# A change to a kernel

A Trainium2 kernel in Tile for eight cores. Each change is traced through the code before it is run; then its result is given, and at the end why.

## The inputs

From the reference program:

~~~python
kernel_name = 'mk_adj_preln_d2_adj_r2_608ef7'
_drawn_inputs = setup_float32
def setup_float32(seed: int=0):
    np.random.seed(seed)
    _w = jnp.asarray
    def _rec_inputs():
        import jax
        import jax.numpy as jnp
        _gk = jax.random.key(0)
        x = -0.0002928 + 1 * jax.random.normal(jax.random.fold_in(_gk, 1), (4096, 256), jnp.float32)
        _a = jax.random.bernoulli(jax.random.fold_in(_gk, 2), 0.000976562, (4096, 4096))
        _a = jnp.logical_or(_a, jnp.swapaxes(_a, -1, -2))
        _a = jnp.logical_or(_a, jnp.eye(4096, dtype=bool))
        _af = _a.astype(jnp.float32)
        adj = _af
        return (x, adj)
    x, adj = _rec_inputs()
    def _L0_gnn_setup():
        import jax, jax.numpy as jnp
        import numpy as np
        N = 4096
        D = 256
        L = 2
        NEG_SLOPE = 0.01
        def _gat_layer(x, W, adj):
            proj = x @ W
            Wh, Ws = jnp.split(proj, 2, axis=-1)
            scores = Wh @ Ws.T
            a = jax.nn.softmax(scores, axis=-1) * adj
            out = a @ Wh
            out = out + x
            return jax.nn.leaky_relu(out, NEG_SLOPE)
        key = jax.random.key(0)
        k1, k2, k3 = jax.random.split(key, 3)
        inputs = jax.random.normal(k1, (N, D), dtype=jnp.float32)
        adj = jax.random.randint(k2, (N, N), 0, 2).astype(jnp.float32)
        W_stack = jax.random.normal(k3, (L, D, 2 * D), dtype=jnp.float32) * (1.0 / np.sqrt(D))
        return {'inputs': inputs, 'adj': adj, 'W_stack': W_stack}
    _L0_gnn_all = _L0_gnn_setup()
    _L0_gnn_in = {k: v for k, v in _L0_gnn_all.items() if k in ('W_stack',)}
    del _L0_gnn_all
    def _L1_gnn_setup():
        import jax, jax.numpy as jnp
        import numpy as np
        N = 4096
        IN_C = 256
        OUT_C = 256
        key = jax.random.key(0)
        k1, k2, k3 = jax.random.split(key, 3)
        adj_matrix = jax.random.uniform(k1, (N, N), dtype=jnp.float32)
        x = jax.random.uniform(k2, (N, IN_C), dtype=jnp.float32)
        weight = jax.random.uniform(k3, (IN_C, OUT_C), dtype=jnp.float32) / 4 - 0.125
        return {'x': x, 'adj_matrix': adj_matrix, 'weight': weight}
    _L1_gnn_all = _L1_gnn_setup()
    _L1_gnn_in = {k: v for k, v in _L1_gnn_all.items() if k in ('weight',)}
    del _L1_gnn_all
    return {'x': x, 'adj': adj, 'L0_gnn_W_stack': _L0_gnn_in['W_stack'], 'L1_gnn_weight': _L1_gnn_in['weight']}
def setup_float32(seed=0):
    import zlib
    import numpy as np
    out = dict(_drawn_inputs(seed))
    spreads = {}
    factors = {'L0_gnn_W_stack': 3.848}
    for name, (base, spread) in spreads.items():
        noise = np.random.default_rng([zlib.crc32(name.encode()), seed]).standard_normal(out[name].shape)
        drawn = base * np.exp(spread * noise) if base else spread * noise
        out[name] = jnp.asarray(drawn.astype(out[name].dtype))
    for name, factor in factors.items():
        out[name] = (out[name] * factor).astype(out[name].dtype)
    return out
def setup_inputs():
    return {k: jnp.asarray(v).astype(jnp.bfloat16) for k, v in setup_float32(0).items()}
~~~

## The kernel

This version passes the check below.

~~~python
from contextlib import ExitStack
import concourse.bass as bass
import concourse.tile as tile
from concourse import mybir
BF = mybir.dt.bfloat16
HF = mybir.dt.float16
F32 = mybir.dt.float32
AF = mybir.ActivationFunctionType
ALU = mybir.AluOpType
AX = mybir.AxisListType
ET = mybir.EngineType
N, D, R, T = 4096, 256, 8, 4
P = 128
EPS = 1e-5
SLOPE = 0.01
def input_shard_spec():
    rows = (("core_a", "core_b", "hbm"), None)
    return {"x": rows, "adj": rows}
def kernel(tc, ins, outs):
    nc = tc.nc
    out = outs[0]
    with ExitStack() as es_:
        pool = lambda name, bufs: es_.enter_context(tc.sbuf_pool(name=name, bufs=bufs))
        pspool = lambda name, bufs: es_.enter_context(tc.psum_pool(name=name, bufs=bufs))
        const, keep, work, ework = pool("const", 1), pool("keep", 1), pool("work", 2), pool("ework", 3)
        adjp, small, snd_p = pool("adjp", 3), pool("small", 3), pool("snd_p", 3)
        ps_s, ps_t, ps_o = pspool("ps_s", 2), pspool("ps_t", 2), pspool("ps_o", 2)
        kv = [[keep.tile([P, R, 512], HF, name=f"kv{l}_{c}") for c in range(T)] for l in range(2)]
        gg = [keep.tile([P, R, D], HF, name=f"gg{c}") for c in range(T)]
        og = [keep.tile([P, R, D], BF, name=f"og{c}") for c in range(T)]
        cc = es_.enter_context(tc.collective(
            replica_groups=[list(range(R))], shared_outs=[a[:] for a in (*kv[0], *kv[1], *gg, *og)], sems=16,
        ))
        es_.enter_context(tc.manual_schedule(engines={ET.PE, ET.DVE, ET.Activation, ET.Pool, ET.SP}))
        nc.scalar.preload_act_table_set("natural_log_exp_and_others")
        x0 = keep.tile([P, T, D], BF, name="x0")
        nc.sync.dma_start(out=x0[:], in_=ins["x"].rearrange("(t p) d -> p t d", p=P))
        wst = [const.tile([P, 2, 512], BF, name=f"wst{l}") for l in range(2)]
        wv = ins["L0_gnn_W_stack"].rearrange("l (k p) e -> l p k e", p=P)
        nc.sync.dma_start(out=wst[0][:], in_=wv[0])
        adj = [None] * T
        def load_adj(t):
            adj[t] = adjp.tile([P, N], BF, name="adj")
            (nc.sync if t == 0 else nc.gpsimd).dma_start(out=adj[t][:], in_=ins["adj"][t * P:(t + 1) * P, :])
        load_adj(0)
        zw = const.tile([P, 512], BF, name="zw")
        nc.vector.memset(zw[:], 0.0)
        ident = const.tile([P, P], BF, name="ident")
        nc.gpsimd.memset(ident[:], 0.0)
        nc.gpsimd.affine_select(
            out=ident[:], in_=ident[:], compare_op=ALU.not_equal, fill=1.0, base=0,
            pattern=[[-1, P]], channel_multiplier=1,
        )
        identh = const.tile([P, P], HF, name="identh")
        nc.vector.tensor_copy(identh[:], ident[:])
        eps_t = const.tile([P, 1], F32, name="eps_t")
        nc.vector.memset(eps_t[:], EPS)
        warm = ps_o.tile([P, 512], F32, name="o")
        for _ in range(9):
            nc.tensor.matmul(warm[:], zw[:, 0:P], zw[:], start=True, stop=True)
        at = [[keep.tile([P, R, P], BF, name=f"at{t}_{c}") for c in range(T)] for t in range(T)]
        resid = [[keep.tile([P, D], HF, name=f"res{l}_{t}") for t in range(T)] for l in range(2)]
        xr = [keep.tile([P, D], F32, name=f"xr{t}") for t in range(T)]
        qt = [[keep.tile([P, 2, P], HF, name=f"qt{l}_{t}") for t in range(T)] for l in range(2)]
        gown = [keep.tile([P, D], HF, name=f"gown{t}") for t in range(T)]
        dinv = keep.tile([P, T], F32, name="dinv")
        ldinv = keep.tile([P, T], F32, name="ldinv")
        deg = keep.tile([P, T], F32, name="deg")
        def bcast(dst, src, sem):
            inc = cc.remote_dma_broadcast_einops(dst[:], src[:], remote_sem=cc.sems[sem], repeat="R p f -> S p R f")
            cc.wait_inc(cc.sems[sem], inc, acquire=[dst[:]])
        def proj_a(l, t):
            tp = ps_o.tile([P, 2, P], HF, name="o")
            for k in range(2):
                nc.tensor.transpose(tp[:, k, :], resid[l][t][:, k * P:(k + 1) * P], identh[:])
            hT = work.tile([P, 2, P], HF, name="hT")
            nc.scalar.activation(out=hT[:], in_=tp[:], func=AF.Copy)
            return hT
        def proj_b(l, t, hT):
            pj = ps_o.tile([P, 512], F32, name="o")
            for k in range(2):
                nc.tensor.matmul(pj[:, 0:D], hT[:, k, :], wst[l][:, k, 0:D], start=k == 0, stop=k == 1)
            for m in range(2):
                for k in range(2):
                    nc.tensor.matmul(
                        pj[:, D + m * P:D + (m + 1) * P], wst[l][:, k, D + m * P:D + (m + 1) * P], hT[:, k, :],
                        start=k == 0, stop=k == 1,
                    )
            snd = snd_p.tile([P, 512], HF, name="snd")
            nc.scalar.activation(out=snd[:], in_=pj[:], func=AF.Copy)
            bcast(kv[l][t], snd, l * T + t)
            return snd
        def proj_c(l, t, snd):
            tq = ps_o.tile([P, 2, P], HF, name="o")
            for k in range(2):
                nc.tensor.transpose(tq[:, k, :], snd[:, k * P:(k + 1) * P], identh[:])
            nc.scalar.activation(out=qt[l][t][:], in_=tq[:], func=AF.Copy)
        def adj_tr(t, c):
            tp = ps_t.tile([P, R, P], BF, name="tp")
            for r in range(R):
                o = r * 512 + c * P
                nc.tensor.transpose(tp[:, r, :], adj[t][:, o:o + P], ident[:])
            nc.scalar.activation(out=at[t][c][:], in_=tp[:], func=AF.Copy)
        mv = small.tile([P, T, 2], F32, name="mv0")
        lv = small.tile([P, T], F32, name="lv0")
        sc = small.tile([P, T], F32, name="sc0")
        for t in range(T):
            bst = small.tile([P, 6], F32, name="ln_st")
            nc.vector.bn_stats(out=bst[:], in_=x0[:, t, :])
            nc.vector.bn_aggr(out=mv[:, t, :], in_=bst[:])
        cent = [work.tile([P, D], F32, name="f32p" if t % 2 else "f32w") for t in range(T)]
        for a, b in ((0, 1), (1, T)):
            nc.scalar.activation(out=lv[:, a:b], in_=mv[:, a:b, 1], func=AF.Ln, bias=eps_t[:])
            nc.scalar.activation(out=sc[:, a:b], in_=lv[:, a:b], func=AF.Exp, scale=-0.5)
        for t in range(T):
            nc.vector.tensor_scalar(
                out=cent[t][:], in0=x0[:, t, :], scalar1=mv[:, t, 0:1], scalar2=0.0, op0=ALU.subtract, op1=ALU.max
            )
            nc.vector.tensor_scalar(out=resid[0][t][:], in0=cent[t][:], scalar1=sc[:, t:t + 1], scalar2=None, op0=ALU.mult)
        snds = []
        hT = proj_a(0, 0)
        for t in range(T):
            nxt = proj_a(0, t + 1) if t + 1 < T else None
            snds.append(proj_b(0, t, hT))
            hT = nxt
        for t in range(T):
            proj_c(0, t, snds[t])
            adj_tr(0, t)
        nc.gpsimd.dma_start(out=wst[1][:], in_=wv[1])
        load_adj(1)
        wg = const.tile([P, 2, D], BF, name="wg")
        nc.gpsimd.dma_start(out=wg[:], in_=ins["L1_gnn_weight"].rearrange("(k p) e -> p k e", p=P))
        load_adj(2)
        def degree_ops(t):
            da = work.tile([P, D], F32, name="da")
            yield lambda: nc.gpsimd.tensor_tensor(out=da[:], in0=adj[t][:, 0:D], in1=adj[t][:, D:2 * D], op=ALU.add)
            for b in range(2, N // D):
                yield lambda b=b: nc.gpsimd.tensor_tensor(out=da[:], in0=da[:], in1=adj[t][:, b * D:(b + 1) * D], op=ALU.add)
            yield lambda: nc.vector.reduce_sum(deg[:, t:t + 1], da[:], axis=AX.X)
        st = {}
        def s_stage(l, t, c):
            s = ps_s.tile([P, 1024], F32, name="s")
            if (l, t) not in st:
                st[l, t] = dict(nm=small.tile([P, T], F32, name="nm"), ls=small.tile([P, T], F32, name="ls"), obs=[], n=0, np=0)
            d = st[l, t]
            i = d["n"]
            d["n"] += 1
            nm = d["nm"]
            hm = small.tile([P, 2], F32, name="hm")
            for h in range(2):
                for k in range(2):
                    nc.tensor.matmul(
                        s[:, h * 512:(h + 1) * 512], qt[l][t][:, k, :],
                        kv[l][c][:, h * 4:(h + 1) * 4, D + k * P:D + (k + 1) * P], start=k == 0, stop=k == 1,
                    )
                nc.vector.reduce_max(hm[:, h:h + 1], s[:, h * 512:(h + 1) * 512], axis=AX.X, negate=True)
            nc.vector.tensor_tensor(out=nm[:, i:i + 1], in0=hm[:, 0:1], in1=hm[:, 1:2], op=ALU.min)
            e = ework.tile([P, 1024], HF, name="e")
            nc.scalar.activation(out=e[:], in_=s[:], func=AF.Exp, bias=nm[:, i:i + 1], accum_out=d["ls"][:, i:i + 1])
            return e
        def t_stage(l, t, c, e):
            tp = ps_t.tile([P, R, P], HF, name="tp")
            for r in range(R):
                nc.tensor.transpose(tp[:, r, :], e[:, r * P:(r + 1) * P], identh[:])
            pt = ework.tile([P, R, P], HF, name="pt")
            nc.vector.tensor_tensor(out=pt[:], in0=tp[:], in1=at[t][c][:], op=ALU.mult)
            return pt
        def o_stage(l, t, c, pt):
            o = ps_o.tile([P, D], F32, name="o")
            for r in range(R):
                nc.tensor.matmul(o[:], pt[:, r, :], kv[l][c][:, r, 0:D], start=r == 0, stop=r == R - 1)
            obs = st[l, t]["obs"]
            if len(obs) < T - 1:
                ob = work.tile([P, D], F32, name=f"ob{len(obs)}")
                nc.scalar.activation(out=ob[:], in_=o[:], func=AF.Copy)
                obs.append(ob)
                return None
            return o
        def weights_a(l, t):
            d = st[l, t]
            d["nmin"] = small.tile([P, 1], F32, name="nmin")
            nc.vector.tensor_reduce(out=d["nmin"][:], in_=d["nm"][:], axis=AX.X, op=ALU.min)
            d["w"] = small.tile([P, T], F32, name="w")
            nc.scalar.activation(out=d["w"][:], in_=d["nm"][:], func=AF.Exp, scale=-1.0, bias=d["nmin"][:])
        def weights_b(l, t):
            d = st[l, t]
            junk = small.tile([P, T], F32, name="junk")
            lt = small.tile([P, 1], F32, name="lt")
            nc.vector.scalar_tensor_tensor(
                out=junk[:], in0=d["w"][:], scalar=1.0, in1=d["ls"][:],
                op0=ALU.mult, op1=ALU.mult, accum_out=lt[:],
            )
            rl = small.tile([P, 1], F32, name="rl")
            nc.vector.reciprocal(rl[:], lt[:])
            wl = small.tile([P, T], F32, name="wl")
            nc.vector.tensor_scalar(out=wl[:], in0=d["w"][:], scalar1=rl[:], scalar2=None, op0=ALU.mult)
            d["wl"] = wl
            d["acc"] = resid[l][t]
        def partial(l, t):
            d = st[l, t]
            for i in range(d["np"], len(d["obs"])):
                ob = d["obs"][i]
                d["np"] += 1
                na = work.tile([P, D], F32, name="f32w")
                nc.gpsimd.tensor_scalar(out=ob[:], in0=ob[:], scalar1=d["wl"][:, i:i + 1], scalar2=0.0, op0=ALU.mult, op1=ALU.add)
                nc.gpsimd.tensor_tensor(out=na[:], in0=ob[:], in1=d["acc"][:], op=ALU.add)
                d["acc"] = na
        def finish(l, t, o):
            d = st[l, t]
            pre = work.tile([P, D], F32, name="f32p")
            nc.vector.scalar_tensor_tensor(
                out=pre[:], in0=o[:], scalar=d["wl"][:, T - 1:T], in1=d["acc"][:], op0=ALU.mult, op1=ALU.add
            )
            if l == 0:
                nc.vector.scalar_tensor_tensor(out=resid[1][t][:], in0=pre[:], scalar=SLOPE, in1=pre[:], op0=ALU.mult, op1=ALU.max)
                return
            xo = work.tile([P, D], F32, name="f32p")
            nc.vector.scalar_tensor_tensor(out=xo[:], in0=pre[:], scalar=SLOPE, in1=pre[:], op0=ALU.mult, op1=ALU.max)
            nc.vector.tensor_tensor(out=xr[t][:], in0=xo[:], in1=x0[:, t, :], op=ALU.add)
            bst = small.tile([P, 6], F32, name="ln_st")
            nc.vector.bn_stats(out=bst[:], in_=xr[t][:])
            mv = small.tile([P, 2], F32, name="g_mv")
            nc.vector.bn_aggr(out=mv[:], in_=bst[:])
            lv = small.tile([P, 1], F32, name="g_lv")
            nc.scalar.activation(out=lv[:], in_=mv[:, 1:2], func=AF.Ln, bias=eps_t[:])
            sc = small.tile([P, 1], F32, name="g_sc")
            nc.scalar.activation(out=sc[:], in_=lv[:], func=AF.Exp, scale=-0.5, bias=ldinv[:, t:t + 1])
            d["g"] = (mv, sc)
        def finish_g(t):
            mv, sc = st[1, t]["g"]
            nb = small.tile([P, 1], F32, name="g_nb")
            nc.vector.scalar_tensor_tensor(out=nb[:], in0=mv[:, 0:1], scalar=-1.0, in1=sc[:], op0=ALU.mult, op1=ALU.mult)
            nc.scalar.activation(out=gown[t][:], in_=xr[t][:], func=AF.Relu, scale=sc[:], bias=nb[:])
            bcast(gg[t], gown[t], 8 + t)
        items = [(0, t, c) for t in range(T) for c in range(T)]
        items += [(1, *a) for a in ((0, 0), (0, 1), (0, 2), (1, 0), (1, 1), (0, 3), (1, 2), (1, 3))]
        items += [(1, t, c) for t in (2, 3) for c in range(T)]
        last_of = {(l, t): max(n for n, i in enumerate(items) if i[:2] == (l, t)) for l in range(2) for t in range(T)}
        zt = [None, None]
        def z_own(pr):
            z = zt[pr] = ps_s.tile([P, 2, 2, P], F32, name="s")
            for q in range(2):
                for m in range(2):
                    nc.tensor.matmul(
                        z[:, q, m, :], gown[pr * 2 + q][:, m * P:(m + 1) * P],
                        identh[:], start=q == 0 and m == 0, stop=False, skip_group_check=True,
                    )
        def z_part(t, c):
            z = zt[t // 2]
            for r in range(R):
                for m in range(2):
                    nc.tensor.matmul(
                        z[:, t % 2, m, :], gg[c][:, r, m * P:(m + 1) * P], at[t][c][:, r, :],
                        start=False, stop=False, skip_group_check=True,
                    )
        def z_fin(t):
            zb = work.tile([P, 2, P], HF, name="zb")
            nc.vector.tensor_copy(zb[:], zt[t // 2][:, t % 2])
            po = ps_o.tile([P, D], F32, name="o")
            for k in range(2):
                nc.tensor.matmul(po[:], zb[:, k, :], wg[:, k, :], start=k == 0, stop=k == 1)
            rl = work.tile([P, D], F32, name="f32w")
            nc.scalar.activation(out=rl[:], in_=po[:], func=AF.Relu, scale=dinv[:, t:t + 1])
            fo = work.tile([P, D], BF, name="fo")
            nc.vector.tensor_tensor(out=fo[:], in0=rl[:], in1=xr[t][:], op=ALU.add)
            bcast(og[t], fo, 12 + t)
            nc.sync.dma_start(out=out.rearrange("(r t p) d -> t p r d", r=R, t=T)[t], in_=og[t][:])
        dq = [op for t in range(T) for op in degree_ops(t)]
        NI = len(items)
        es, pts = {}, {}
        pend_a, pend_b, pend_c, pend_g = [], [], [], []
        es[0] = s_stage(*items[0])
        for n in range(NI + 2):
            prev = n - 2
            lt_prev = items[prev][:2] if prev >= 0 and last_of[items[prev][:2]] == prev else None
            lt_cur = items[n][:2] if n < NI and last_of[items[n][:2]] == n else None
            if n == 6:
                load_adj(3)
            if lt_cur:
                weights_a(*lt_cur)
            if n + 1 < NI:
                es[n + 1] = s_stage(*items[n + 1])
            if pend_a:
                l_, t_ = pend_a.pop(0)
                pend_b.append((l_, t_, proj_a(l_, t_)))
            elif pend_c:
                proj_c(*pend_c.pop(0))
            if pend_g:
                finish_g(pend_g.pop(0))
            if lt_cur:
                weights_b(*lt_cur)
            if prev >= 0:
                o = o_stage(*items[prev], pts.pop(prev))
                if lt_cur:
                    partial(*lt_cur)
                if items[n - 1:n] and last_of[items[n - 1][:2]] == n - 1:
                    partial(*items[n - 1][:2])
                if o is not None:
                    finish(*lt_prev, o)
                    if lt_prev[0] == 0:
                        pend_a.append((1, lt_prev[1]))
                    else:
                        pend_g.append(lt_prev[1])
            if n < NI:
                pts[n] = t_stage(*items[n], es.pop(n))
            if pend_b:
                l_, t_, hT_ = pend_b.pop(0)
                pend_c.append((l_, t_, proj_b(l_, t_, hT_)))
            if 4 <= n + 2 < 16:
                adj_tr(*items[n + 2][1:])
            for _ in range(5):
                if dq and n >= 1:
                    dq.pop(0)()
            if n == 18:
                d1 = small.tile([P, T], F32, name="d1")
                nc.scalar.activation(out=d1[:], in_=deg[:], func=AF.Ln, bias=1.0)
                nc.scalar.activation(out=dinv[:], in_=d1[:], func=AF.Exp, scale=-0.5)
                nc.vector.tensor_scalar(out=ldinv[:], in0=d1[:], scalar1=-0.5, scalar2=None, op0=ALU.mult)
        finish_g(pend_g.pop(0))
        z_own(0)
        for t in range(2):
            for c in range(3):
                z_part(t, c)
        z_part(0, 3)
        z_own(1)
        z_part(1, 3)
        z_fin(0)
        z_part(2, 0)
        z_fin(1)
        for c in range(1, 4):
            z_part(2, c)
        z_part(3, 0)
        z_fin(2)
        for c in range(1, 4):
            z_part(3, c)
        z_fin(3)
~~~

## The check

Each version is built for the chip and then run in the instruction-level simulator with its race detector on. The run must end, and the outputs must be finite and agree with the reference within bounds. A version can fail by a data race, a semaphore race, a deadlock, NaN or inf, wrong values, a read of memory that it has not written, or a refusal by the build. The simulator fills memory that was never written with NaN and refuses most reads of bytes that still belong to an earlier tile. Tile gives a tile its slot at its first write; tiles of one tag take their slots in the order in which the code first writes them, while other ready work may be reordered; a deadlock over slots is found when the kernel is built.

## Change 1, to the kernel above

~~~diff
--- before.py
+++ after.py
@@ -23,13 +23,13 @@
         pool = lambda name, bufs: es_.enter_context(tc.sbuf_pool(name=name, bufs=bufs))
         pspool = lambda name, bufs: es_.enter_context(tc.psum_pool(name=name, bufs=bufs))
         const, keep, work, ework = pool("const", 1), pool("keep", 1), pool("work", 2), pool("ework", 3)
-        adjp, small, snd_p = pool("adjp", 3), pool("small", 3), pool("snd_p", 3)
-        ps_s, ps_t, ps_o = pspool("ps_s", 2), pspool("ps_t", 2), pspool("ps_o", 2)
+        adjp, small, snd_p, hTp = pool("adjp", 3), pool("small", 3), pool("snd_p", 4), pool("hTp", 4)
+        ps_s, ps_t, ps_o = pspool("ps_s", 4), pspool("ps_t", 2), pspool("ps_o", 2)
         kv = [[keep.tile([P, R, 512], HF, name=f"kv{l}_{c}") for c in range(T)] for l in range(2)]
         gg = [keep.tile([P, R, D], HF, name=f"gg{c}") for c in range(T)]
-        og = [keep.tile([P, R, D], BF, name=f"og{c}") for c in range(T)]
+        og = [kv[0][c][:, 0:4, :].rearrange("p a (b f) -> p (a b) f", b=2).bitcast(BF) for c in range(T)]
         cc = es_.enter_context(tc.collective(
-            replica_groups=[list(range(R))], shared_outs=[a[:] for a in (*kv[0], *kv[1], *gg, *og)], sems=16,
+            replica_groups=[list(range(R))], shared_outs=[a[:] for a in (*kv[0], *kv[1], *gg)], sems=16,
         ))
         es_.enter_context(tc.manual_schedule(engines={ET.PE, ET.DVE, ET.Activation, ET.Pool, ET.SP}))
         nc.scalar.preload_act_table_set("natural_log_exp_and_others")
@@ -41,8 +41,9 @@
         adj = [None] * T
         def load_adj(t):
             adj[t] = adjp.tile([P, N], BF, name="adj")
-            (nc.sync if t == 0 else nc.gpsimd).dma_start(out=adj[t][:], in_=ins["adj"][t * P:(t + 1) * P, :])
+            nc.sync.dma_start(out=adj[t][:], in_=ins["adj"][t * P:(t + 1) * P, :])
         load_adj(0)
+        load_adj(1)
         zw = const.tile([P, 512], BF, name="zw")
         nc.vector.memset(zw[:], 0.0)
         ident = const.tile([P, P], BF, name="ident")
@@ -66,15 +67,20 @@
         dinv = keep.tile([P, T], F32, name="dinv")
         ldinv = keep.tile([P, T], F32, name="ldinv")
         deg = keep.tile([P, T], F32, name="deg")
+        degh = keep.tile([P, T, 2], F32, name="degh")
         def bcast(dst, src, sem):
-            inc = cc.remote_dma_broadcast_einops(dst[:], src[:], remote_sem=cc.sems[sem], repeat="R p f -> S p R f")
-            cc.wait_inc(cc.sems[sem], inc, acquire=[dst[:]])
-        def proj_a(l, t):
-            tp = ps_o.tile([P, 2, P], HF, name="o")
+            dst = dst if isinstance(dst, bass.AP) else dst[:]
+            inc = cc.remote_dma_broadcast_einops(dst, src[:], remote_sem=cc.sems[sem], repeat="R p f -> S p R f")
+            cc.wait_inc(cc.sems[sem], inc, acquire=[dst])
+        def proj_a(l, t, early=False):
+            tp = ps_s.tile([P, 2, P], HF, name="s") if early else ps_o.tile([P, 2, P], HF, name="o")
             for k in range(2):
                 nc.tensor.transpose(tp[:, k, :], resid[l][t][:, k * P:(k + 1) * P], identh[:])
-            hT = work.tile([P, 2, P], HF, name="hT")
-            nc.scalar.activation(out=hT[:], in_=tp[:], func=AF.Copy)
+            hT = hTp.tile([P, 2, P], HF, name="hT")
+            if early:
+                nc.vector.tensor_copy(hT[:], tp[:])
+            else:
+                nc.scalar.activation(out=hT[:], in_=tp[:], func=AF.Copy)
             return hT
         def proj_b(l, t, hT):
             pj = ps_o.tile([P, 512], F32, name="o")
@@ -95,12 +101,15 @@
             for k in range(2):
                 nc.tensor.transpose(tq[:, k, :], snd[:, k * P:(k + 1) * P], identh[:])
             nc.scalar.activation(out=qt[l][t][:], in_=tq[:], func=AF.Copy)
-        def adj_tr(t, c):
+        def adj_tr(t, c, dve=False):
             tp = ps_t.tile([P, R, P], BF, name="tp")
             for r in range(R):
                 o = r * 512 + c * P
                 nc.tensor.transpose(tp[:, r, :], adj[t][:, o:o + P], ident[:])
-            nc.scalar.activation(out=at[t][c][:], in_=tp[:], func=AF.Copy)
+            if dve:
+                nc.vector.tensor_copy(at[t][c][:], tp[:])
+            else:
+                nc.scalar.activation(out=at[t][c][:], in_=tp[:], func=AF.Copy)
         mv = small.tile([P, T, 2], F32, name="mv0")
         lv = small.tile([P, T], F32, name="lv0")
         sc = small.tile([P, T], F32, name="sc0")
@@ -117,31 +126,31 @@
                 out=cent[t][:], in0=x0[:, t, :], scalar1=mv[:, t, 0:1], scalar2=0.0, op0=ALU.subtract, op1=ALU.max
             )
             nc.vector.tensor_scalar(out=resid[0][t][:], in0=cent[t][:], scalar1=sc[:, t:t + 1], scalar2=None, op0=ALU.mult)
-        snds = []
-        hT = proj_a(0, 0)
-        for t in range(T):
-            nxt = proj_a(0, t + 1) if t + 1 < T else None
-            snds.append(proj_b(0, t, hT))
-            hT = nxt
+        hTs = [proj_a(0, t, True) for t in range(T)]
+        snds = [proj_b(0, t, hTs[t]) for t in range(T)]
+        nc.sync.dma_start(out=wst[1][:], in_=wv[1])
+        wg = const.tile([P, 2, D], BF, name="wg")
+        nc.sync.dma_start(out=wg[:], in_=ins["L1_gnn_weight"].rearrange("(k p) e -> p k e", p=P))
         for t in range(T):
             proj_c(0, t, snds[t])
-            adj_tr(0, t)
-        nc.gpsimd.dma_start(out=wst[1][:], in_=wv[1])
-        load_adj(1)
-        wg = const.tile([P, 2, D], BF, name="wg")
-        nc.gpsimd.dma_start(out=wg[:], in_=ins["L1_gnn_weight"].rearrange("(k p) e -> p k e", p=P))
-        load_adj(2)
+            adj_tr(0, t, t % 2 == 1)
+        da = [keep.tile([P, D], F32, name=f"da{t}") for t in range(2, T)]
+        def degree_dve(t, h):
+            junk = const.tile([P, 2048], BF, name="djunk")
+            nc.vector.tensor_scalar(
+                out=junk[:], in0=adj[t][:, h * 2048:(h + 1) * 2048], scalar1=1.0, scalar2=0.0,
+                op0=ALU.mult, op1=ALU.add, accum_out=degh[:, t, h:h + 1],
+            )
         def degree_ops(t):
-            da = work.tile([P, D], F32, name="da")
-            yield lambda: nc.gpsimd.tensor_tensor(out=da[:], in0=adj[t][:, 0:D], in1=adj[t][:, D:2 * D], op=ALU.add)
+            a = da[t - 2]
+            yield lambda: nc.gpsimd.tensor_tensor(out=a[:], in0=adj[t][:, 0:D], in1=adj[t][:, D:2 * D], op=ALU.add)
             for b in range(2, N // D):
-                yield lambda b=b: nc.gpsimd.tensor_tensor(out=da[:], in0=da[:], in1=adj[t][:, b * D:(b + 1) * D], op=ALU.add)
-            yield lambda: nc.vector.reduce_sum(deg[:, t:t + 1], da[:], axis=AX.X)
+                yield lambda b=b: nc.gpsimd.tensor_tensor(out=a[:], in0=a[:], in1=adj[t][:, b * D:(b + 1) * D], op=ALU.add)
         st = {}
         def s_stage(l, t, c):
-            s = ps_s.tile([P, 1024], F32, name="s")
+            s = [ps_s.tile([P, 512], F32, name="s") for _ in range(2)]
             if (l, t) not in st:
-                st[l, t] = dict(nm=small.tile([P, T], F32, name="nm"), ls=small.tile([P, T], F32, name="ls"), obs=[], n=0, np=0)
+                st[l, t] = dict(nm=small.tile([P, T], F32, name="nm"), ls=small.tile([P, 2 * T], F32, name="ls"), obs=[], n=0)
             d = st[l, t]
             i = d["n"]
             d["n"] += 1
@@ -150,18 +159,21 @@
             for h in range(2):
                 for k in range(2):
                     nc.tensor.matmul(
-                        s[:, h * 512:(h + 1) * 512], qt[l][t][:, k, :],
+                        s[h][:], qt[l][t][:, k, :],
                         kv[l][c][:, h * 4:(h + 1) * 4, D + k * P:D + (k + 1) * P], start=k == 0, stop=k == 1,
                     )
-                nc.vector.reduce_max(hm[:, h:h + 1], s[:, h * 512:(h + 1) * 512], axis=AX.X, negate=True)
+                nc.vector.reduce_max(hm[:, h:h + 1], s[h][:], axis=AX.X, negate=True)
             nc.vector.tensor_tensor(out=nm[:, i:i + 1], in0=hm[:, 0:1], in1=hm[:, 1:2], op=ALU.min)
-            e = ework.tile([P, 1024], HF, name="e")
-            nc.scalar.activation(out=e[:], in_=s[:], func=AF.Exp, bias=nm[:, i:i + 1], accum_out=d["ls"][:, i:i + 1])
+            e = [ework.tile([P, 512], HF, name=f"e{h}") for h in range(2)]
+            for h in range(2):
+                nc.scalar.activation(
+                    out=e[h][:], in_=s[h][:], func=AF.Exp, bias=nm[:, i:i + 1], accum_out=d["ls"][:, h * T + i:h * T + i + 1]
+                )
             return e
         def t_stage(l, t, c, e):
             tp = ps_t.tile([P, R, P], HF, name="tp")
             for r in range(R):
-                nc.tensor.transpose(tp[:, r, :], e[:, r * P:(r + 1) * P], identh[:])
+                nc.tensor.transpose(tp[:, r, :], e[r // 4][:, (r % 4) * P:(r % 4 + 1) * P], identh[:])
             pt = ework.tile([P, R, P], HF, name="pt")
             nc.vector.tensor_tensor(out=pt[:], in0=tp[:], in1=at[t][c][:], op=ALU.mult)
             return pt
@@ -180,31 +192,30 @@
             d = st[l, t]
             d["nmin"] = small.tile([P, 1], F32, name="nmin")
             nc.vector.tensor_reduce(out=d["nmin"][:], in_=d["nm"][:], axis=AX.X, op=ALU.min)
-            d["w"] = small.tile([P, T], F32, name="w")
-            nc.scalar.activation(out=d["w"][:], in_=d["nm"][:], func=AF.Exp, scale=-1.0, bias=d["nmin"][:])
+            d["w"] = small.tile([P, 2, T], F32, name="w")
+            for h in range(2):
+                nc.scalar.activation(out=d["w"][:, h, :], in_=d["nm"][:], func=AF.Exp, scale=-1.0, bias=d["nmin"][:])
         def weights_b(l, t):
             d = st[l, t]
-            junk = small.tile([P, T], F32, name="junk")
+            junk = small.tile([P, 2 * T], F32, name="junk")
             lt = small.tile([P, 1], F32, name="lt")
             nc.vector.scalar_tensor_tensor(
-                out=junk[:], in0=d["w"][:], scalar=1.0, in1=d["ls"][:],
+                out=junk[:], in0=d["w"][:].rearrange("p h c -> p (h c)"), scalar=1.0, in1=d["ls"][:],
                 op0=ALU.mult, op1=ALU.mult, accum_out=lt[:],
             )
             rl = small.tile([P, 1], F32, name="rl")
             nc.vector.reciprocal(rl[:], lt[:])
             wl = small.tile([P, T], F32, name="wl")
-            nc.vector.tensor_scalar(out=wl[:], in0=d["w"][:], scalar1=rl[:], scalar2=None, op0=ALU.mult)
+            nc.vector.tensor_scalar(out=wl[:], in0=d["w"][:, 0, :], scalar1=rl[:], scalar2=None, op0=ALU.mult)
             d["wl"] = wl
             d["acc"] = resid[l][t]
-        def partial(l, t):
-            d = st[l, t]
-            for i in range(d["np"], len(d["obs"])):
-                ob = d["obs"][i]
-                d["np"] += 1
-                na = work.tile([P, D], F32, name="f32w")
-                nc.gpsimd.tensor_scalar(out=ob[:], in0=ob[:], scalar1=d["wl"][:, i:i + 1], scalar2=0.0, op0=ALU.mult, op1=ALU.add)
-                nc.gpsimd.tensor_tensor(out=na[:], in0=ob[:], in1=d["acc"][:], op=ALU.add)
-                d["acc"] = na
+        def partial(l, t, i):
+            d = st[l, t]
+            na = hTp.tile([P, D], F32, name="acc")
+            nc.vector.scalar_tensor_tensor(
+                out=na[:], in0=d["obs"][i][:], scalar=d["wl"][:, i:i + 1], in1=d["acc"][:], op0=ALU.mult, op1=ALU.add
+            )
+            d["acc"] = na
         def finish(l, t, o):
             d = st[l, t]
             pre = work.tile([P, D], F32, name="f32p")
@@ -264,18 +275,26 @@
             fo = work.tile([P, D], BF, name="fo")
             nc.vector.tensor_tensor(out=fo[:], in0=rl[:], in1=xr[t][:], op=ALU.add)
             bcast(og[t], fo, 12 + t)
-            nc.sync.dma_start(out=out.rearrange("(r t p) d -> t p r d", r=R, t=T)[t], in_=og[t][:])
-        dq = [op for t in range(T) for op in degree_ops(t)]
+            nc.sync.dma_start(out=out.rearrange("(r t p) d -> t p r d", r=R, t=T)[t], in_=og[t])
+        dq = [op for t in range(2, T) for op in degree_ops(t)]
+        aq = [(t, c) for t in range(2, T) for c in range(T)]
         NI = len(items)
         es, pts = {}, {}
         pend_a, pend_b, pend_c, pend_g = [], [], [], []
+        degree_dve(0, 0)
+        degree_dve(0, 1)
         es[0] = s_stage(*items[0])
+        for c in range(T):
+            adj_tr(1, c, c % 2 == 1)
+        degree_dve(1, 0)
+        degree_dve(1, 1)
+        load_adj(2)
+        load_adj(3)
         for n in range(NI + 2):
             prev = n - 2
             lt_prev = items[prev][:2] if prev >= 0 and last_of[items[prev][:2]] == prev else None
+            lt_mid = items[n - 1][:2] if 1 <= n <= NI and last_of[items[n - 1][:2]] == n - 1 else None
             lt_cur = items[n][:2] if n < NI and last_of[items[n][:2]] == n else None
-            if n == 6:
-                load_adj(3)
             if lt_cur:
                 weights_a(*lt_cur)
             if n + 1 < NI:
@@ -289,13 +308,13 @@
                 finish_g(pend_g.pop(0))
             if lt_cur:
                 weights_b(*lt_cur)
+                partial(*lt_cur, 0)
+            if lt_mid:
+                partial(*lt_mid, 1)
             if prev >= 0:
                 o = o_stage(*items[prev], pts.pop(prev))
-                if lt_cur:
-                    partial(*lt_cur)
-                if items[n - 1:n] and last_of[items[n - 1][:2]] == n - 1:
-                    partial(*items[n - 1][:2])
                 if o is not None:
+                    partial(*lt_prev, 2)
                     finish(*lt_prev, o)
                     if lt_prev[0] == 0:
                         pend_a.append((1, lt_prev[1]))
@@ -306,12 +325,16 @@
             if pend_b:
                 l_, t_, hT_ = pend_b.pop(0)
                 pend_c.append((l_, t_, proj_b(l_, t_, hT_)))
-            if 4 <= n + 2 < 16:
-                adj_tr(*items[n + 2][1:])
-            for _ in range(5):
-                if dq and n >= 1:
+            if n >= 4 and aq:
+                adj_tr(*aq.pop(0))
+            for _ in range(2):
+                if dq and n >= 4:
                     dq.pop(0)()
-            if n == 18:
+            if n == 21:
+                for t in range(2):
+                    nc.vector.reduce_sum(deg[:, t:t + 1], degh[:, t, :], axis=AX.X)
+                for t in range(2, T):
+                    nc.vector.reduce_sum(deg[:, t:t + 1], da[t - 2][:], axis=AX.X)
                 d1 = small.tile([P, T], F32, name="d1")
                 nc.scalar.activation(out=d1[:], in_=deg[:], func=AF.Ln, bias=1.0)
                 nc.scalar.activation(out=dinv[:], in_=d1[:], func=AF.Exp, scale=-0.5)
~~~

### Trace

1. Hunks in order.
 - Pools: `snd_p` 3 to 4, new `hTp` with 4, `ps_s` 2 to 4. `og` becomes a view of `kv[0][c]` and leaves `shared_outs`.
 - `load_adj` always on `nc.sync`; `load_adj(1)` early. New `degh`. `bcast` takes an AP.
 - `proj_a(early)` uses tag "s" and a VectorE copy; `hT` moves to `hTp`. `adj_tr(dve)` may copy on VectorE.
 - Prologue reordered; `wst[1]`, `wg` on sync. `da` in `keep`; `degree_dve` for t=0,1.
 - `s` and `e` split in halves; `ls` is [P,8]; `w` is [P,2,4].
 - `partial` is one VectorE op per call, tag "acc".
 - Loop: `aq`, `dq` from n=4, `lt_mid`, degree reductions at n=21.

2. PSUM. "s" holds [P,512] F32 = 2 KiB, four banks. `ps_t` holds [P,8,128] 2-byte = 2 KiB, two banks. `ps_o` two. The sum is 8, which is what PSUM has. The z tile [P,2,2,128] F32 is also 2 KiB, one bank, so the `first_mm` at q=0, m=0 still covers all of it.

3. SBUF. Added: da 2048, djunk 4096, hTp 4×(512+1024)=6144, snd 1024, a few hundred bytes in small and degh. Removed: og 16384, work's hT and da 2×1536=3072. `e` halves keep the same total. The net is a fall of about 6 KiB against a passing version, so space is not the matter.

4. Does the `og` view have the right shape? `kv[0][c][:, 0:4, :]` is [P,4,512] HF; splitting 512 by b=2 and merging gives [P,8,256]; BF has the same 2 bytes. It is contiguous, 4096 bytes in the row, partition from dim 0 alone. It matches `[t]` of "t p r d" and the old tile. `in_=og[t]` takes the AP. `kv[0]` is in `shared_outs`, so the destination lies in shared memory. If the view is not a `bass.AP`, `dst[:]` still gives the full view.

5. Can a peer's `og[t]` broadcast land in `kv[0][t]` while this core still reads it? Core A sends `fo` for t=0 after `z_fin(0)`, which reads z after `z_part(0, 3)`. That reads `gg[3]`, whose wait needs core B's `gown[3]`. B's `gown[3]` follows `finish(1,3)`, whose `o` matmuls stand on B's TensorE after every layer-0 `s_stage` and `o_stage`, the only readers of `kv[0]`. The Trainium skill's TensorE page states that MATMULs start and complete in program order. Thus B's last read of `kv[0]` is finished before B sends `gg[3]`. Later t follow on the same accumulations or later. Earlier writes into `kv[0]` were waited on by those readers. Ordered, through the semaphore of `gg[3]`.

6. Early projection: four `proj_a` take four "s" slots and four `hT` slots; VectorE copies after all `resid[0]` writes. `proj_b` t=2 needs the "o" slot of t=0, released by the ScalarE copy into `snd`; four `snd` slots stay held until `proj_c`. `proj_c(0,0)` needs "o" from t=2, released by its ScalarE copy, already queued. No wait points forward.

7. adj slots: 0,1,2 are fresh. `load_adj(3)` needs adj[0]'s readers gone: `adj_tr(0,*)`, `degree_dve(0,0)`, `degree_dve(0,1)`, all written before it and none depending on adj[3]. `degree_ops` no longer covers t=0, so no later reader of adj[0] exists. Even where the sync queue stalls there, the only printed sync work behind it is the output stores. Which queue issues the broadcast is not printed; since the readers need nothing behind the load, no cycle arises either way.

8. `at` readiness. at[0], at[1] are written before the loop. `aq` pops at n=4..11: at[2][0] at n=4, used by `t_stage` at n=8; at[3][0] at n=8, used at n=12; at[3][3] at n=11, used at n=15. In `tp`, adj_tr(1,2) and adj_tr(1,3) need the slots of adj_tr(1,0) and adj_tr(1,1); the ScalarE copy of adj_tr(1,0) stands behind the `Exp` of item 0, which needs only earlier TensorE and VectorE work.

9. Degree. `dq` has 2×15=30 ops, two per trip from n=4, ending at n=18; the reductions stand at n=21. `degree_dve`: x·1, sum into `degh[:, t, h]`, an F32 cell; halves 0:2048 and 2048:4096. `djunk` has one slot, reused on one engine without readers. Is the bf16 `out` a low-precision accumulation? The accumulator is F32 and the junk is only 0/1; the Trainium skill does not state the builder's check, so a little doubt stays. First use of `ldinv`: (1,0) ends at item 21, `finish` at n=23, after n=21. `dinv` is used in `z_fin`.

10. Softmax halves. One `nm[:, i]` serves both halves, as the min of the negated maxima. Sums land in columns i and 4+i; `w[:, 0, :]` and `w[:, 1, :]` are equal, and "p h c -> p (h c)" pairs column h·4+c with `ls` column h·T+i. All 8 columns are written by the four items. `wl` from `w[:, 0, :]` is right. Transposes: r=5 reads `e[1]` columns 128:256, which is old column 640. Right.

11. `s` slots: item n+1 takes two while item n's two are read by exps already queued; the two reused belong to item n-1. Fine. z tiles take two slots at the end, after the last exps.

12. `partial` indexes. Item run a..a+3: at n=a+3, obs[0] came at n=a+2; obs[1] came at n=a+3, used at a+4; obs[2] came at a+4, used at a+5 before `finish`. For (1,0), items 16,17,18,21: obs at n=18,19,20; used at 21,22,23. For (1,1), items 19,20,22,23: obs at 21,22,24; used at 23,24,25. Last, (1,3): n=31,32,33, `lt_mid` at n=32 reading items[31]. All exist.

13. Slots for those. "acc" order near the interleave: A0,A1 at 21,22; B0 then A2 at 23; B1 at 24, on A0's slot, whose reader A1 is done. C0 at n=27 takes A1's slot, read by A2. With two buffers, ob2 of (1,0) is read at 23 and that of (1,1) written at 24. "wl", "nm", "ls" with three hold at most two live groups. No clash.

14. Operands: the new VectorE copies from PSUM read 2-byte data and write SBUF. `partial` has both tensors in SBUF at partition 0. No Pool instruction touches PSUM.

15. Weighing: no fault found. The riskiest access is the remote write of `og` into `kv[0]`, closed by `z_part(0, 3)` reading `gg[3]` before `z_fin(0)`. Remaining doubt lies in unseen builder checks on the view and on `accum_out`. The forecast is a pass.

Verdict before the run: it passes the check (chance of passing: 83 in 100).

### Result

The version passed the check.

## Why change 1 passed

A near version deadlocked:

~~~text
concourse.bass_interp.DeadlockException: Deadlock detected!
Tile f32w_1588 (needed by I-1589, InstTensorScalarPtr from kernel.py::215) is waiting for a slot of tag 'f32w' (without tag= or offset=, a tile's tag is its name) of pool 'work' (bufs=2); all of that tag's slots are held by f32w_1525, f32w_1577.
If the tiles on a line above must be live at the same time, raise bufs= for their tag or give some of them another tag.
Core 0, ins I-1591, InstTensorScalarPtr from kernel.py::222 deadlocked waiting for instruction I-1589, InstTensorScalarPtr from kernel.py::215 to complete in instruction I-1591
[cut]
~~~

From that version to this one:

~~~diff
--- before.py
+++ after.py
@@ -212,5 +212,5 @@
         def partial(l, t, i):
             d = st[l, t]
-            na = work.tile([P, D], F32, name="f32w")
+            na = hTp.tile([P, D], F32, name="acc")
             nc.vector.scalar_tensor_tensor(
                 out=na[:], in0=d["obs"][i][:], scalar=d["wl"][:, i:i + 1], in1=d["acc"][:], op0=ALU.mult, op1=ALU.add
~~~

The place most likely to break is `partial` where items (1,0) and (1,1) interleave. Rule (code and message): each call writes a new `na` while reading the old `d["acc"]`, so a running sum needs a second slot until that read is done.

(1,0) has items 16, 17, 18, 21, and (1,1) has 19, 20, 22, 23. The printed order is A0 at n=21, A1 at n=22, and at n=23 `partial(*lt_cur, 0)`, which is B0, then `partial(*lt_prev, 2)`, which is A2. While A2 is written, A1 and B0 are both live: three tiles. `hTp` gives "acc" four slots, so A2 gets a free one.

In the near version the tag was "f32w" of `work`, with bufs=2. B0 took A0's slot; A2 then needed A1's, which only A2's own read frees, while B0 waits for B1 at n=24. The message fits: I-1589 in `partial` lacks a slot and I-1591 in `finish` waits for it. That f32w_1525 and f32w_1577 are A1 and B0 is likely; the message does not say.

In the original kernel all three (1,0) sums were written at n=21, before B0. At n=23 the slot B1 needed was freed by `finish` on VectorE, which needed nothing from B1.

On a chip. No chip run of this version is shown, and a pass in the simulator leaves that open.

The trace in hindsight. The forecast was right. Step 13 decided it: it lists "B0 then A2 at 23" and gives B1 A0's slot, which implies four slots without collision. It does not say that A1, B0 and A2 must be live together, and step 15 ranks the `og` view as riskiest instead.

One step is false. Step 13: "C0 at n=27 takes A1's slot, read by A2". After B1 on A0's slot, B2 at n=25 takes A1's; C0 takes A2's, whose reader is `finish` of (1,0). The conclusion is unaffected.

Step 7 leaves the broadcast's queue open as not printed. The pass settles, for the checker, step 9's doubt on `accum_out` and step 15's on the view.

To carry over. When an accumulator that writes a new tile per step is spread over several trips, lay out the tag's first writes where two groups interleave, and count the old sum, the other group's sum and the new one against bufs.
